# A change to a kernel

A Trainium2 kernel in Tile. Each change is traced through the code before it is run; then its result is given, and at the end why.

## The inputs

The reference program's inputs, by name, type and shape:

~~~text
x: float32 [8, 256, 512]
pos_BxS: int32 [8, 256]
cond_2048: float32 [8, 512]
mask_1x1xSxS_ff0: float32 [1, 1, 256, 256]
L0_cond_ln1_w: float32 [512]
L0_cond_ln1_tw: float32 [512, 512]
L0_cond_ln2_w: float32 [512]
L0_cond_ln2_tw: float32 [512, 512]
L0_cond_Wq: float32 [512, 512]
L0_cond_Wk: float32 [64, 512]
L0_cond_Wv: float32 [64, 512]
L0_cond_Wo: float32 [512, 512]
L0_cond_Wg: float32 [2048, 512]
L0_cond_Wu: float32 [2048, 512]
L0_cond_Wd: float32 [512, 2048]
L1_cond_Wqkv: float32 [1536, 512]
L1_cond_q_bias: float32 [512]
L1_cond_v_bias: float32 [512]
L1_cond_scale_mul_log: float32 [1, 16, 1, 1]
L1_cond_Wproj: float32 [512, 512]
L1_cond_bproj: float32 [512]
L1_cond_Wada: float32 [3072, 512]
L1_cond_bada: float32 [3072]
L1_cond_Wfc1: float32 [2048, 512]
L1_cond_bfc1: float32 [2048]
L1_cond_Wfc2: float32 [512, 2048]
L1_cond_bfc2: float32 [512]
L2_cond_W_ada: float32 [1024, 512]
L2_cond_b_ada: float32 [1024]
L2_cond_Wq: float32 [512, 512]
L2_cond_Wkd: float32 [128, 512]
L2_cond_Wku: float32 [128, 128]
L2_cond_Wvu: float32 [128, 128]
L2_cond_Wo: float32 [512, 512]
L3_cond_W1: float32 [8, 64, 256]
L3_cond_b1: float32 [8, 256]
L3_cond_W2: float32 [8, 256, 64]
L3_cond_b2: float32 [8, 64]
L3_cond_emb_W: float32 [512, 1024]
L3_cond_emb_b: float32 [1024]
L3_cond_ln_g: float32 [512]
L3_cond_ln_b: float32 [512]
L3_cond_out_W: float32 [512, 512]
L3_cond_out_b: float32 [512]
~~~

## The kernel

This version passes the check below. Parts that the changes do not touch are left out, as marked.

~~~python
import math
from contextlib import ExitStack
import numpy as np
import concourse.bacc as bacc
import concourse.bass as bass
import concourse.tile as tile
from concourse import mybir
from concourse.bass_utils import run_bass_kernel_spmd
from concourse.masks import make_identity
F32 = mybir.dt.float32
I32 = mybir.dt.int32
AF = mybir.ActivationFunctionType
# ... lines 13 to 15 left out
P = 128
B, S, D = 8, 256, 512
NT = B * S // P
TB = S // P
KC = D // P
BIG = 3.0e38
BUFS = {"mm": 2, "turn": 2}
MASKED = -1.0e30
VEC = {}
# ... lines 25 to 56 left out
def constants():
    f32 = np.float32
    freqs = (f32(1.0) / f32(10000.0) ** (np.arange(0, 32, 2, dtype=f32) / f32(32))).astype(f32)
    ang = np.arange(S, dtype=f32)[:, None] * freqs[None, :]
    cos = np.cos(ang.astype(np.float64)).astype(f32)
    sin = np.sin(ang.astype(np.float64)).astype(f32)
# ... lines 63 to 65 left out
    hidden = ((np.abs(k - i) > 64) & (k % 64 != 0)) | (k // P > i // P)
    mask = np.where(hidden, f32(MASKED), f32(0.0))
    mask = np.concatenate([mask[:P, :P], mask[P:, :]], 1)
# ... lines 69 to 73 left out
def layout(inputs):
    a = {k: np.asarray(v) for k, v in inputs.items()}
    def t(name):
        return np.ascontiguousarray(a[name].T)
# ... lines 78 to 89 left out
    rows = {
# ... lines 91 to 124 left out
class Program:
    def __init__(self, ctx, tc, d, out):
        self.ctx, self.tc, self.nc, self.d, self.out = ctx, tc, tc.nc, d, out
        self.n = 0
    def pool(self, ctx, name, bufs=1, psum=False):
        return ctx.enter_context(
            self.tc.tile_pool(
                name=name, bufs=bufs, reuse_waits="tile", **({"space": PSUM} if psum else {})
            )
        )
    def t(self, pool, shape, tag, bufs=None, dtype=F32):
        self.n += 1
        bufs = bufs or BUFS.get(tag)
        kw = {} if bufs is None else {"bufs": bufs}
        return pool.tile(list(shape), dtype, tag=tag, name=f"{tag}_{self.n}", **kw)
    def setup(self):
        nc, d, ctx = self.nc, self.d, self.ctx
        self.const = self.pool(ctx, "const")
        self.xp = self.pool(ctx, "xp")
        self.wqkvp = self.pool(ctx, "wqkvp")
        self.wop = self.pool(ctx, "wop")
        self.wbigp = self.pool(ctx, "wbigp")
# ... lines 147 to 151 left out
        self.pos = self.t(c, [P, NT], "pos", dtype=I32)
# ... lines 153 to 155 left out
        self.ident = self.t(c, [P, P], "ident")
        make_identity(nc, self.ident)
        self.neg_half = self.t(c, [P, 32], "neg_half")
# ... lines 159 to 163 left out
        self.mod1 = self.t(c, [P, 16, B], "mod1")
# ... lines 165 to 173 left out
    def v(self, name):
        at, n = VEC[name]
        return self.vec[:, at : at + n]
# ... lines 177 to 184 left out
    def cond_rows(self, ps, w, at, cond):
        m = self.t(ps, [P, D], "mm")
        for k in range(KC):
            for i, c in enumerate(at):
                self.nc.tensor.matmul(
# ... lines 190 to 193 left out
                    stop=(k == KC - 1),
                    skip_group_check=True,
                )
        return m
# ... lines 198 to 204 stand in the diff
            self.copy(i, rows[r, :], m[r, :])
        m = self.t(ps, [P, D], "mm")
        for c in range(KC):
            nc.tensor.transpose(
                m[:, c * P : (c + 1) * P], rows[:, c * P : (c + 1) * P], self.ident
            )
        m = m.rearrange("p (c r) -> p c r", c=KC)
        return [m[:, :, 32 * i : 32 * i + B] for i in range(len(at))]
    def ada_01_load(self):
        self.ada01 = self.t(self.wbigp, [P, KC, 4096], "wbig")
# ... lines 215 to 220 stand in the diff
    def ada_1_load(self):
        for i in range(3):
# ... lines 223 to 227 left out
    def ada_1(self, pool, ps):
        nc = self.nc
        for g in range(2):
            i = ROWS.index("bgamma1") + g
            nc.sync.dma_start(
                self.gammas[32 * g : 32 * g + B, :],
                self.d["rows"][i : i + 1, :].to_broadcast([B, D]),
            )
        m = self.cond_rows(ps, self.ada01, [1024, 1024 + D], self.scondT)
# ... lines 237 to 242 stand in the diff
            mod = self.mod1[:, 4 * i : 4 * i + 4, :]
            by = b[i // 2][:, 4 * (i % 2) : 4 * (i % 2) + 4, :]
            if i < 2:
# ... lines 246 to 251 stand in the diff
        self.load(w[:, :, 1024:2048], "emb_W")
        self.ada23 = w
    def ada_23(self, pool, ps):
        nc = self.nc
        ms = self.modulation(pool, ps, self.ada23, [0, D], self.condT)
        b = self.vb("b_ada")
        nc.vector.scalar_tensor_tensor(
# ... lines 259 to 264 stand in the diff
        nc.vector.scalar_tensor_tensor(
            s[:, 0:4, :], ms[0], 1.0, b[:, 0:4, :], ALU.add, ALU.add
        )
        nc.vector.tensor_tensor(s[:, 4:8, :], ms[1], b[:, 4:8, :], ALU.add)
        nc.vector.tensor_tensor(self.mod3[:, 0:4, :], s[:, 0:4, :], self.vb("ln_g"), ALU.mult)
        nc.vector.tensor_tensor(self.mod3[:, 4:8, :], s[:, 0:4, :], self.vb("ln_b"), ALU.mult)
# ... lines 271 to 296 stand in the diff
                self.nc.vector.tensor_copy(out, in_)
            else:
                self.nc.vector.tensor_scalar(out, in_, scale, None, ALU.mult)
        elif scale is None:
            self.nc.scalar.copy(out, in_)
        else:
            self.nc.scalar.activation(out, in_, AF.Copy, scale=scale)
    def modulated(self, i, out, in_, scale, shift):
        if shift is None:
            self.copy(i, out, in_, scale)
        elif i % 2 == 0:
# ... lines 308 to 314 stand in the diff
            m = self.t(ps, [P, 512], tag)
            for c in range(fit):
                for j, r in enumerate(rows):
                    self.nc.tensor.transpose(
                        m[:, c * per + j * P : c * per + (j + 1) * P],
                        r[:, (c0 + c) * P : (c0 + c + 1) * P],
                        self.ident,
                    )
            for c in range(fit):
                for b in range(per // S):
                    evacuate(
                        c0 + c + b,
                        hT[:, c0 + c, b * S : (b + 1) * S],
                        m[:, c * per + b * S : c * per + (b + 1) * S],
# ... lines 329 to 334 stand in the diff
            try:
                next(steps)
            except StopIteration as end:
                return end.value
# ... lines 339 to 357 stand in the diff
        a = self.t(pool, [P, D], "rope_a", 2)
        b = self.t(pool, [P, D], "rope_b", 2)
        def halves(t):
            return t[:, :w].rearrange("p (h t e) -> p h t e", t=2, e=half)
        def spread(t, s):
            return t[:, s, :].unsqueeze(1).to_broadcast([P, heads, half])
        q, av, bv = halves(in_), halves(a), halves(b)
        for s in range(2):
# ... lines 366 to 373 stand in the diff
        wide = [n * P for n in key_tiles]
# ... lines 375 to 388 stand in the diff
            rows = P // hd
            for j0 in range(0, 4, rows):
                for q in range(TB):
                    for j in range(j0, j0 + rows):
# ... lines 393 to 398 left out
        def softmax(s):
            tot = self.t(pool, [P, 4, TB], "tot", 3)
            inv = self.t(pool, [P, 4, TB], "inv", 3)
# ... lines 402 to 408 stand in the diff
                        low, s[j].rearrange("p (q k) -> p q k", q=TB), AX.X, ALU.max, negate=True
                    )
                for q in range(TB):
                    cols = slice(at[q], at[q] + wide[q])
# ... lines 413 to 419 left out
                    nc.scalar.activation(
                        p[:, cols], src[:, cols], AF.Exp, bias=low[:, q : q + 1], scale=sign,
                        accum_out=tot[:, j, q : q + 1],
                    )
                ps_.append(p)
# ... lines 425 to 443 stand in the diff
            for n, (k, q) in enumerate(pairs):
                nc.tensor.transpose(
                    m[:, n * P : (n + 1) * P],
# ... lines 447 to 455 stand in the diff
                for k in range(TB):
                    mine = [n for n, (kk, q) in enumerate(pairs) if kk == k]
                    q0 = pairs[mine[0]][1]
                    for i in range(per):
                        j = c * per + i
                        nc.tensor.matmul(
                            o[i * hd : (i + 1) * hd, c * S + q0 * P : (c + 1) * S],
                            value(got[b][1], g, j, k),
                            pT[j][:, mine[0] * P : (mine[-1] + 1) * P],
                            start=(k == 0),
# ... lines 466 to 513 stand in the diff
            self.inv_freq.unsqueeze(1).to_broadcast(shape),
# ... lines 515 to 521 stand in the diff
        def less(out, k, c):
            nc.vector.scalar_tensor_tensor(out, k, -c, ang, ALU.mult, ALU.add)
# ... lines 524 to 530 stand in the diff
            (low, LOW[0]), (high, HIGH[3]), (low, LOW[1]), (high, HIGH[4]), (low, LOW[2]),
            (high, HIGH[5]),
        ):
            less(ang, k, c)
        fold = rounded(ang, 2 * math.pi)
# ... lines 536 to 548 stand in the diff
            pool = self.pool(ctx, "a0")
            ps = self.pool(ctx, "a0ps", psum=True)
            for i in range(TB):
# ... lines 552 to 556 left out
            wo = self.t(self.wop, [P, KC, D], "wo")
            self.load(wo, "wo0T")
            for i in range(TB, 2 * TB):
                self.load_x(i)
# ... lines 561 to 575 stand in the diff
                    cs = cos[:, i, 0:1, :].to_broadcast([P, 2, 32])
# ... lines 577 to 589 stand in the diff
                    nc.scalar.copy(v[:, t, :], kv[:, 64:128])
                    kr = self.t(pool, [P, 2, 64], "kr", 2)
# ... lines 592 to 598 stand in the diff
                        nc.tensor.transpose(
                            m[:, c * P : (c + 1) * P], qr[:, c * P : (c + 1) * P], self.ident
                        )
                    self.copy(
                        t, qT[:, :, tok], m.rearrange("p (c q) -> p c q", c=KC), 0.125
                    )
# ... lines 605 to 618 stand in the diff
                    return (
                        lambda q: qT[rows, c, q * P : (q + 1) * P],
                        lambda n: kT[rows, 0:n],
                    )
                got[b] = (scores, v)
            def finish(b, ctxT):
# ... lines 625 to 636 stand in the diff
        views = []
        for i, name in enumerate(names):
            n = self.d[name].shape[0] // P
            view = flat[:, 8192 * i : 8192 * (i + 1)].rearrange("p (k f) -> p k f", k=n)
            self.load(view, name)
            views.append(view)
        self.big = views
    def mlp(self, ps, n_tiles, width, unit, down, h, finish):
        nc = self.nc
        ahead = h(0)
        for c in range(NT // n_tiles):
            hT = ahead
# ... lines 649 to 656 left out
            last = None
            for i in range(n):
# ... lines 659 to 661 left out
                last = a
                if i == 1 and c + 1 < NT // n_tiles:
                    ahead = h(c + 1)
# ... lines 665 to 667 left out
    def layer0_mlp(self):
        nc = self.nc
        with ExitStack() as ctx:
# ... lines 671 to 676 left out
            def h(c):
                return self.h(
                    pool, ps, "tr", range(4 * c, 4 * c + 4), 1e-6, self.mod0, 4, None, rms=True,
                    bufs=2,
                )
            def unit(hT, i):
                cols = slice(i * P, (i + 1) * P)
# ... lines 684 to 692 left out
            def finish(i, o):
                nc.vector.tensor_tensor(self.x[i], self.x[i], o, ALU.add)
# ... lines 695 to 700 left out
    def gamma(self, pool, ps, tag, b, g, pick_tag="pick", pick_bufs=1):
        rows = slice(32 * g, 32 * g + B)
        pick = self.t(pool, [64, P], pick_tag, pick_bufs)[rows, :]
        self.nc.vector.tensor_copy(
            pick, self.ident[rows, 32 * g + b : 32 * g + b + 1].to_broadcast([B, P])
        )
        m = self.t(ps, [P, 512], tag)
        self.nc.tensor.matmul(m, pick, self.gammas[rows, :], start=True, stop=True)
        t = self.t(pool, [P, D], "gamma", 1)
        self.nc.scalar.copy(t, m)
        return t
    def gated(self, pool, x, o, bias, gamma, tag="y", bufs=2):
        nc = self.nc
        y = self.t(pool, [P, D], tag, bufs)
        nc.vector.tensor_tensor(y, o, bias, ALU.add)
        nc.gpsimd.tensor_tensor(y, y, gamma, ALU.mult)
        nc.gpsimd.tensor_tensor(x, x, y, ALU.add)
    def layer1_attention(self):
        nc, d = self.nc, self.d
        with ExitStack() as ctx:
            pool = self.pool(ctx, "a1")
            ps = self.pool(ctx, "a1ps", psum=True)
            w, wo = self.w1qkv, self.w1o
            q_bias = self.row(pool, "q_bias")
            bproj = self.row(pool, "bproj")
            bias = self.t(pool, [P, TB * S], "bias")
# ... lines 727 to 731 left out
            nc.sync.dma_start(sm, d["sm_log"].to_broadcast([P, 16]))
            nc.vector.tensor_scalar(sm, sm, float(np.log(np.float32(100.0))), None, ALU.min)
            nc.scalar.activation(sm, sm, AF.Exp)
            self.load_big("wfc1T", "wfc2T")
            def heads(t):
# ... lines 737 to 768 stand in the diff
                    nc.gpsimd.tensor_tensor(ss, ss, self.neg_half, ALU.pow)
                    nc.gpsimd.tensor_tensor(ss[:, 0:16], ss[:, 0:16], sm, ALU.mult)
# ... lines 771 to 790 stand in the diff
                        lambda q: qT[rows, g, q * P : (q + 1) * P],
                        lambda n: kT[rows, g, 0:n],
# ... lines 793 to 810 stand in the diff
        with ExitStack() as ctx:
            pool = self.pool(ctx, "m1")
            ps = self.pool(ctx, "m1ps", psum=True)
# ... lines 814 to 830 left out
            def finish(i, o):
                b, t = divmod(i, TB)
                if t == 0:
                    gammas[b] = self.gamma(pool, ps, "tr", b, 1)
                self.gated(pool, self.x[i], o, bfc2, gammas[b])
# ... lines 836 to 844 left out
    def layer2(self):
        nc, d = self.nc, self.d
        with ExitStack() as ctx:
            pool = self.pool(ctx, "a2")
            ps = self.pool(ctx, "a2ps", psum=True)
            w, wo = self.w2, self.w2o
# ... lines 851 to 854 left out
            mask = self.t(pool, [P, 384], "mask")
            nc.sync.dma_start(mask, d["mask2"])
            self.load_layer3()
            def project(b, got):
                hT = yield from self.h_steps(
                    pool, ps, "mm", [TB * b, TB * b + 1], 1e-5, self.mod2, 0, 4
# ... lines 861 to 882 stand in the diff
                    )
                    ka, kb = self.rope(pool, kv, cs, sn, 4, 16)
                    nc.scalar.copy(v[:, t, :], kv[:, 128:256])
# ... lines 886 to 892 stand in the diff
                        nc.tensor.transpose(
                            m[:, c * P : (c + 1) * P], qr[:, c * P : (c + 1) * P], self.ident
                        )
                    self.copy(
                        t, qT[:, :, tok], m.rearrange("p (c q) -> p c q", c=KC),
                        1.0 / math.sqrt(32.0),
                    )
# ... lines 900 to 906 stand in the diff
                        lambda q: qT[rows, g, q * P : (q + 1) * P],
                        lambda n: kT[rows, 0:n],
                    )
                got[b] = (scores, v)
            def finish(b, ctxT):
# ... lines 912 to 925 stand in the diff
        self.w3a = w[:, 0:1024].rearrange("p (c f) -> p c f", c=4)
        self.nc.sync.dma_start(self.w3a, self.d["w1"])
# ... lines 928 to 934 left out
    def layer3(self):
        nc = self.nc
        n_tiles = 4
        n_chunks = NT // n_tiles
        b1 = self.v("b1")
        b2 = self.v("b2")
        with ExitStack() as ctx:
            pool = self.pool(ctx, "l3")
            ps = self.pool(ctx, "l3ps", psum=True)
            out_b = self.row(pool, "out_b")
            def turned(c):
                xT = self.t(pool, [P, KC, n_tiles * P], "xT", 1)
                rows = [self.x[n_tiles * c + t] for t in range(n_tiles)]
                self.feature_major(
                    ps, "turn", rows, xT, lambda i, out, in_, k, b: self.copy(i, out, in_)
                )
                return xT
            def hidden(xT, k):
                got = [[], []]
                for f in range(2):
                    ms = [self.t(ps, [P, 512], "h", 4) for _ in range(2)]
                    for j in range(2):
                        rows = slice(64 * j, 64 * j + 64)
                        nc.tensor.matmul(
                            ms[j], self.w3a[rows, k, f * P : (f + 1) * P], xT[rows, k, :],
                            start=True, stop=True,
                        )
                    for j in range(2):
                        e = 2 * k + j
                        g = self.t(pool, [P, 512], "g", 10)
                        nc.scalar.activation(
                            g, ms[j], AF.Gelu, bias=b1[:, 2 * e + f : 2 * e + f + 1]
                        )
                        got[j].append(g)
                return got
            def projected(yT, k, g):
                m = self.t(ps, [P, 512], "yT", 1)
                for f in range(2):
                    for j in range(2):
                        nc.tensor.matmul(
                            m[64 * j : 64 * j + 64, :], self.w3b[:, 2 * k + j, f, :], g[j][f],
# ... lines 976 to 992 stand in the diff
                    m = self.t(ps, [P, 512], "turn")
                    for k in range(KC):
                        nc.tensor.transpose(
                            m[:, k * P : (k + 1) * P], yT[:, k, t * P : (t + 1) * P], self.ident
# ... lines 997 to 1004 stand in the diff
                def evacuate(i, out, in_, k, b):
                    at = b0 + b
                    nc.scalar.activation(
                        out, in_, AF.Silu,
                        bias=self.mod3[:, 4 + k, at : at + 1],
                        scale=self.mod3[:, k, at : at + 1],
                    )
                self.feature_major(ps, "turn", rows, sT, evacuate)
                def out(t):
                    i = n_tiles * c + t
                    o = self.t(ps, [P, 512], "o", 1)
                    self.product(
# ... lines 1017 to 1030 stand in the diff
        self.setup()
        self.layer0_attention()
        self.layer0_mlp()
# ... lines 1034 to 1053 left out
~~~

## The check

Each version is built for the chip and then run in the instruction-level simulator with its race detector on. The run must end, and the outputs must be finite and agree with the reference within bounds. A version can fail by a data race, a semaphore race, a deadlock, NaN or inf, wrong values, a read of memory that it has not written, or a refusal by the build. The simulator fills memory that was never written with NaN and refuses most reads of bytes that still belong to an earlier tile. Tile gives a tile its slot at its first write; tiles of one tag take their slots in the order in which the code first writes them, while other ready work may be reordered; a deadlock over slots is found when the kernel is built. The race detector takes semaphore waits and drains, with what follows from them, as order. Queue order serves between TensorE's matmuls and transposes, except in the row-tile case below; on another engine it does not order a compute instruction's write after an earlier compute instruction's read, whatever the distance. It also counts as data races, when nothing orders them, two engines on one PSUM bank and 32-partition quadrant, reads included; two matmuls from different row tiles of one tiling mode into one bank and quadrant; and two Pool instructions in which different Q7 cores both read or both write the same 16 partitions, the cores being counted from each operand's start partition. A wait on an engine's compute instruction covers its earlier compute instructions. Most reads of SBUF or PSUM bytes last written under another tensor's name are refused, padding included.

## Change 1, to the kernel above

~~~diff
--- before.py
+++ after.py
@@ -198,7 +198,7 @@
     def modulation(self, pool, ps, w, at, cond):
         nc = self.nc
         m = self.cond_rows(ps, w, at, cond)
-        rows = self.t(pool, [P, D], "p", 6)
+        rows = self.t(pool, [P, D], "rows", 1)
         nc.gpsimd.memset(rows, 0.0)
         for i in range(len(at)):
             r = slice(32 * i, 32 * i + B)
@@ -215,6 +215,7 @@
         self.load(self.ada01[:, :, 0:512], "tw1T")
     def ada_0(self, pool, ps, i):
         (m,) = self.modulation(pool, ps, self.ada01, [512 * i], self.condT)
+        yield 3.9
         self.nc.vector.scalar_tensor_tensor(
             self.mod0[:, 4 * i : 4 * i + 4, :], m, 1.0, self.vb(f"ln{i + 1}_w"), ALU.add, ALU.mult
         )
@@ -237,6 +238,7 @@
         for g in range(2):
             r = slice(32 * g, 32 * g + B)
             nc.vector.tensor_tensor(self.gammas[r, :], m[r, :], self.gammas[r, :], ALU.add)
+        yield 3.6
         b = (self.vb("bscale"), self.vb("bshift"))
         ms = self.modulation(pool, ps, self.ada01, [2048 + i * D for i in range(4)], self.scondT)
         for i, m in enumerate(ms):
@@ -246,6 +248,7 @@
                 nc.vector.scalar_tensor_tensor(mod, m, 1.0, by, ALU.add, ALU.add)
             else:
                 nc.vector.tensor_tensor(mod, m, by, ALU.add)
+        yield 4.5
     def ada_23_load(self):
         w = self.t(self.wbigp, [P, KC, 4096], "wbig")
         self.load(w[:, :, 0:1024], "wada2T")
@@ -259,6 +262,7 @@
             self.mod2[:, 0:4, :], ms[0], 1.0, b[:, 0:4, :], ALU.add, ALU.add
         )
         nc.vector.tensor_tensor(self.mod2[:, 4:8, :], ms[1], b[:, 4:8, :], ALU.add)
+        yield 4.0
         ms = self.modulation(pool, ps, self.ada23, [2 * D, 3 * D], self.scondT)
         b = self.vb("emb_b")
         s = self.t(self.const, [P, 8, B], "eo")
@@ -271,26 +275,35 @@
         nc.vector.tensor_tensor(
             self.mod3[:, 4:8, :], self.mod3[:, 4:8, :], s[:, 4:8, :], ALU.add
         )
-    def normed(self, pool, x, eps, rms=False, bufs=4):
-        nc = self.nc
-        st = self.t(pool, [P, 6], "st", 3)
-        mv = self.t(pool, [P, 2], "mv", 3)
-        r = self.t(pool, [P, 1], "r", 3)
-        n = self.t(pool, [P, D], "n", bufs)
-        nc.vector.bn_stats(st, x)
-        nc.vector.bn_aggr(mv, st)
+        yield 4.0
+    def normed(self, pool, xs, eps, rms=False, bufs=4):
+        nc = self.nc
+        n = len(xs)
+        mv = self.t(pool, [P, n, 2], "mv", 2)
+        r = self.t(pool, [P, n], "r", 2)
+        for i, x in enumerate(xs):
+            st = self.t(pool, [P, 6], "st", 3)
+            nc.vector.bn_stats(st, x)
+            nc.vector.bn_aggr(mv[:, i, :], st)
+        mean, var = mv[:, :, 0], mv[:, :, 1]
         if rms:
-            nc.vector.scalar_tensor_tensor(
-                r, mv[:, 0:1], mv[:, 0:1], mv[:, 1:2], ALU.mult, ALU.add
-            )
+            nc.vector.tensor_tensor(r, mean, mean, ALU.mult)
+            nc.vector.tensor_tensor(r, r, var, ALU.add)
             nc.gpsimd.tensor_scalar(r, r, eps, None, ALU.add)
-            nc.gpsimd.tensor_tensor(r, r, self.neg_half[:, 0:1], ALU.pow)
-            nc.gpsimd.tensor_scalar(n, x, r, None, ALU.mult)
         else:
-            nc.gpsimd.tensor_scalar(r, mv[:, 1:2], eps, None, ALU.add)
-            nc.gpsimd.tensor_tensor(r, r, self.neg_half[:, 0:1], ALU.pow)
-            nc.gpsimd.tensor_scalar(n, x, mv[:, 0:1], r, ALU.subtract, ALU.mult)
-        return n
+            nc.gpsimd.tensor_scalar(r, var, eps, None, ALU.add)
+        nc.gpsimd.tensor_tensor(r, r, self.neg_half[:, 0:n], ALU.pow)
+        rows = []
+        for i, x in enumerate(xs):
+            y = self.t(pool, [P, D], "n", bufs)
+            if rms:
+                nc.vector.tensor_scalar(y, x, r[:, i : i + 1], None, ALU.mult)
+            else:
+                nc.vector.tensor_scalar(
+                    y, x, mv[:, i, 0:1], r[:, i : i + 1], ALU.subtract, ALU.mult
+                )
+            rows.append(y)
+        return rows
     def copy(self, i, out, in_, scale=None):
         if i % 2 == 0:
             if scale is None:
@@ -308,7 +321,10 @@
             self.nc.vector.tensor_scalar(out, in_, scale, shift, ALU.mult, ALU.add)
         else:
             self.nc.scalar.activation(out, in_, AF.Identity, bias=shift, scale=scale)
-    def feature_major(self, ps, tag, rows, hT, evacuate):
+    def feature_major(self, *args):
+        for _ in self.feature_major_steps(*args):
+            pass
+    def feature_major_steps(self, ps, tag, rows, hT, evacuate):
         per = min(len(rows) * P, 512)
         fit = 512 // per
         for c0 in range(0, KC, fit):
@@ -329,6 +345,7 @@
                         c0 + c,
                         b,
                     )
+            yield 0.43
     def h(self, *args, **kw):
         steps = self.h_steps(*args, **kw)
         while True:
@@ -339,19 +356,24 @@
     def h_steps(self, pool, ps, tag, tiles, eps, mod, scale_at, shift_at, rms=False, bufs=1,
                 n_bufs=None):
         n_bufs = n_bufs or len(tiles)
-        rows = [self.normed(pool, self.x[i], eps, rms, n_bufs) for i in tiles]
-        yield
+        rows = self.normed(pool, [self.x[i] for i in tiles], eps, rms, n_bufs)
+        yield None
         hT = self.t(pool, [P, KC, len(tiles) * P], "hT", bufs)
         b0 = tiles[0] // TB
         def evacuate(i, out, in_, c, b):
             scale = mod[:, scale_at + c, b0 + b : b0 + b + 1]
             shift = None if shift_at is None else mod[:, shift_at + c, b0 + b : b0 + b + 1]
             self.modulated(i, out, in_, scale, shift)
-        self.feature_major(ps, tag, rows, hT, evacuate)
+        yield from self.feature_major_steps(ps, tag, rows, hT, evacuate)
         return hT
-    def product(self, out, lhsT, rhs, n=KC):
+    def product(self, *args):
+        for _ in self.product_steps(*args):
+            pass
+    def product_steps(self, out, lhsT, rhs, n=KC):
         for k in range(n):
             self.nc.tensor.matmul(out, lhsT(k), rhs(k), start=(k == 0), stop=(k == n - 1))
+            if k % 2 == 1:
+                yield 2 * 0.853 * out.shape[-1] / 512
     def rope(self, pool, in_, cos, sin, heads, half):
         nc = self.nc
         w = heads * 2 * half
@@ -366,8 +388,8 @@
             nc.vector.tensor_tensor(av[:, :, s, :], q[:, :, s, :], spread(cos, s), ALU.mult)
             nc.vector.tensor_tensor(bv[:, :, s, :], q[:, :, 1 - s, :], spread(sin, s), ALU.mult)
         return a[:, :w], b[:, :w]
-    def attend(self, pool, ps, n_groups, hd, project, value, finish, key_tiles=(2, 2), biased=None,
-               offset=None):
+    def attend(self, pool, ps, n_groups, hd, project, value, finish, work, key_tiles=(2, 2),
+               biased=None, offset=None, extra=None, scaled_by_act=()):
         nc = self.nc
         per = P // hd
         nch = 4 // per
@@ -375,14 +397,25 @@
         at = [0, wide[0]]
         total = sum(wide)
         pairs = [(k, q) for k in range(TB) for q in range(TB) if k < key_tiles[q]]
-        back, got = [], {}
-        ctx = {}
-        def some(n):
-            while n > 0 and back:
-                if next(back[0], back) is back:
-                    back.pop(0)
-                else:
-                    n -= 1
+        queue, got, ctx = [], {}, {}
+        credit = 0.0
+        def some(us):
+            nonlocal credit
+            credit += us
+            while credit > 0 and queue:
+                try:
+                    did = next(queue[0])
+                except StopIteration:
+                    queue.pop(0)
+                    continue
+                if did is not None:
+                    credit -= did
+                elif us < 1e6:
+                    break
+        def rest():
+            nonlocal credit
+            some(1e9)
+            credit = 0.0
         def scored(b, g):
             lhs_rhs = [got[b][0](g, j) for j in range(4)]
             s = [self.t(ps, [P, 512], "sc", 4) for _ in range(4)]
@@ -402,7 +435,7 @@
             lows = self.t(pool, [P, 4, TB], "low", 3)
             ps_ = []
             for j in range(4):
-                p = self.t(pool, [P, total], "p", 6)
+                p = self.t(pool, [P, total], "p", 8)
                 low = lows[:, j, :]
                 if biased is None:
                     nc.vector.tensor_reduce(
@@ -425,19 +458,13 @@
                 if j % 2 == 1:
                     nc.vector.reciprocal(inv[:, j - 1 : j + 1, :], tot[:, j - 1 : j + 1, :])
                     for i in (j - 1, j):
-                        by = inv[:, i, :]
-                        if i % 2 == 0 and wide[0] == wide[1]:
-                            view = ps_[i].rearrange("p (q k) -> p q k", q=TB)
-                            nc.gpsimd.tensor_tensor(
-                                view, view, by.unsqueeze(2).to_broadcast([P, TB, wide[0]]),
-                                ALU.mult,
-                            )
-                            continue
                         for q in range(TB):
-                            cols = slice(at[q], at[q] + wide[q])
-                            nc.vector.tensor_scalar(
-                                ps_[i][:, cols], ps_[i][:, cols], by[:, q : q + 1], None, ALU.mult
-                            )
+                            y = ps_[i][:, at[q] : at[q] + wide[q]]
+                            by = inv[:, i, q : q + 1]
+                            if i in scaled_by_act:
+                                nc.scalar.activation(y, y, AF.Copy, scale=by)
+                            else:
+                                nc.vector.tensor_scalar(y, y, by, None, ALU.mult)
             return ps_
         def turned(j, p):
             m = self.t(ps, [P, 512], "pT", 2)
@@ -447,9 +474,7 @@
                     p[:, at[q] + k * P : at[q] + (k + 1) * P],
                     self.ident,
                 )
-            pT = self.t(pool, [P, total], "pTs", 4)
-            self.copy(j, pT, m[:, :total])
-            return pT
+            self.copy(j, p, m[:, :total])
         def weighted(b, g, pT):
             o = self.t(ps, [P, 512], "mm")
             for c in range(nch):
@@ -466,48 +491,58 @@
                             stop=(k == TB - 1),
                             skip_group_check=True,
                         )
-            out = ctx[b][:, g * nch : (g + 1) * nch, :]
+            out = self.t(pool, [P, nch, S], "ctxT", n_groups * 3 // 2)
             in_ = o[:, : nch * S].rearrange("p (c q) -> p c q", c=nch)
             if offset is None:
                 self.copy(g, out, in_)
             else:
                 self.modulated(g, out, in_, 1.0, offset[:, g : g + 1])
-        back.append(project(0, got))
-        some(1000)
-        back.append(project(1, got))
+            ctx.setdefault(b, []).append(out)
+        def outcome(b):
+            tiles = ctx.pop(b)
+            return finish(b, lambda k, t: tiles[k // nch][:, k % nch, t * P : (t + 1) * P])
+        queue.append(project(0, got))
+        rest()
         last = None
         for i in range(B * n_groups + 1):
+            ahead = None
             if i < B * n_groups:
                 b, g = divmod(i, n_groups)
                 if g == 0:
-                    some(1000)
-                    ctx[b] = self.t(pool, [P, KC, S], "ctxT", 1)
+                    rest()
+                    todo = work[1] if b > 0 else 0.0
+                    if b + 1 < B:
+                        queue.append(project(b + 1, got))
+                        todo += work[0]
+                    if extra is not None and extra(b) is not None:
+                        more, us = extra(b)
+                        queue.append(more)
+                        todo += us
+                    quantum = todo / (3 * n_groups)
                 ahead = (b, g, softmax(scored(b, g)))
-                if g > 0:
-                    some(1)
+            if last is None:
+                some(3 * quantum)
             else:
-                ahead = None
-            if last is not None:
-                b, g, ps_ = last
-                pT = []
+                b, g, pT = last
                 for j in range(4):
-                    pT.append(turned(j, ps_[j]))
-                    some(16 // n_groups // 4 if j % 2 == 0 else 1)
+                    turned(j, pT[j])
+                    if j % 2 == 1:
+                        some(quantum)
                 weighted(b, g, pT)
-                some(1)
                 if g == n_groups - 1:
-                    back.append(finish(b, ctx.pop(b)))
+                    queue.insert(0, outcome(b))
                     got.pop(b)
-                    if b + 2 < B:
-                        back.append(project(b + 2, got))
+                some(quantum)
             last = ahead
-        some(1000)
-    def angles(self, pool, tmp):
-        nc = self.nc
-        shape = [P, NT, 32]
-        pos = self.t(tmp, [P, NT], "posf")
-        nc.vector.tensor_copy(pos, self.pos)
-        ang = self.t(tmp, shape, "p", 6)
+        rest()
+    def angles(self, tmp, cos, sin, tiles):
+        nc = self.nc
+        n = tiles.stop - tiles.start
+        shape = [P, n, 32]
+        cos, sin = cos[:, tiles], sin[:, tiles]
+        pos = self.t(tmp, [P, n], "posf")
+        nc.vector.tensor_copy(pos, self.pos[:, tiles])
+        ang = self.t(tmp, [P, NT, 32], "p", 8)[:, 0:n]
         nc.vector.tensor_tensor(
             ang,
             pos.unsqueeze(2).to_broadcast(shape),
@@ -515,7 +550,7 @@
             ALU.mult,
         )
         def rounded(of, period):
-            k = self.t(tmp, shape, "p", 6)
+            k = self.t(tmp, [P, NT, 32], "p", 8)[:, 0:n]
             nc.vector.tensor_scalar(k, of, 1.0 / period, ROUND, ALU.mult, ALU.add)
             nc.vector.tensor_scalar(k, k, ROUND, None, ALU.subtract)
             return k
@@ -524,7 +559,7 @@
         high = rounded(ang, PERIOD)
         for c in HIGH[:3]:
             less(ang, high, c)
-        rest = self.t(tmp, shape, "p", 6)
+        rest = self.t(tmp, [P, NT, 32], "p", 8)[:, 0:n]
         less(rest, high, sum(HIGH[3:]))
         low = rounded(rest, 2 * math.pi)
         for k, c in (
@@ -536,13 +571,10 @@
         less(ang, fold, LOW[0])
         less(ang, fold, LOW[1] + LOW[2])
         nc.vector.tensor_scalar(ang, ang, PI_BELOW, -PI_BELOW, ALU.min, ALU.max)
-        cos = self.t(pool, [P, NT, 1, 32], "cos0")
-        sin = self.t(pool, [P, NT, 2, 32], "sin0")
         nc.scalar.activation(sin[:, :, 1, :], ang, AF.Sin)
         nc.scalar.activation(sin[:, :, 0, :], ang, AF.Sin, scale=-1.0)
         nc.scalar.activation(rest, ang, AF.Abs)
         nc.scalar.activation(cos[:, :, 0, :], rest, AF.Sin, bias=self.half_pi, scale=-1.0)
-        return cos, sin
     def layer0_attention(self):
         nc = self.nc
         with ExitStack() as ctx:
@@ -561,15 +593,20 @@
             self.ada_1_load()
             for i in range(2 * TB, NT):
                 self.load_x(i)
-            cos, sin = self.angles(pool, pool)
-            self.ada_0(pool, ps, 0)
+            cos = self.t(pool, [P, NT, 1, 32], "cos0")
+            sin = self.t(pool, [P, NT, 2, 32], "sin0")
+            self.angles(pool, cos, sin, slice(0, TB))
+            for _ in self.ada_0(pool, ps, 0):
+                pass
             def project(b, got):
                 hT = yield from self.h_steps(
                     pool, ps, "mm", [TB * b, TB * b + 1], 1e-6, self.mod0, 0, None, rms=True
                 )
                 qT = self.t(pool, [P, KC, S], "qT", 2)
                 kT = self.t(pool, [P, S], "kT", 2)
-                v = self.t(pool, [P, TB, 64], "v", 2)
+                v = self.t(pool, [P, TB, 64], "v", 3)
+                if b == 0:
+                    self.angles(pool, cos, sin, slice(TB, NT))
                 turn = []
                 for t in range(TB):
                     i = TB * b + t
@@ -577,13 +614,14 @@
                     sn = sin[:, i, :, :]
                     tok = slice(t * P, (t + 1) * P)
                     q = self.t(ps, [P, 512], "mm")
-                    self.product(q, lambda k: hT[:, k, tok], lambda k: w[:, k, 0:512])
+                    yield from self.product_steps(
+                        q, lambda k: hT[:, k, tok], lambda k: w[:, k, 0:512]
+                    )
                     qa, qb = self.rope(pool, q, cs, sn, 8, 32)
                     qr = self.t(pool, [P, D], "qr", 2)
                     nc.gpsimd.tensor_tensor(qr, qa, qb, ALU.add)
-                    yield
                     kv = self.t(ps, [P, 512], "mm")
-                    self.product(
+                    yield from self.product_steps(
                         kv[:, 0:128], lambda k: hT[:, k, tok], lambda k: w[:, k, 512:640]
                     )
                     ka, kb = self.rope(pool, kv, cs, sn, 1, 32)
@@ -592,7 +630,6 @@
                     for s in range(2):
                         nc.gpsimd.tensor_tensor(kr[:, s, :], ka, kb, ALU.add)
                     turn.append((t, tok, qr, kr))
-                    yield
                 for t, tok, qr, kr in turn:
                     m = self.t(ps, [P, 512], "mm")
                     for c in range(KC):
@@ -605,14 +642,7 @@
                     m = self.t(ps, [P, 512], "mm")
                     nc.tensor.transpose(m[:, :P], kr.rearrange("p s e -> p (s e)"), self.ident)
                     self.copy(t + 1, kT[:, tok], m[:, :P])
-                    yield
-                if b == 0:
-                    self.ada_1(pool, ps)
-                    self.ada_0(pool, ps, 1)
-                    self.ada_23_load()
-                if b == 1:
-                    self.ada_23(pool, ps)
-                    self.load_big("wgT", "wuT")
+                    yield 0.53
                 def scores(g, j):
                     c, i = divmod(4 * g + j, 2)
                     rows = slice(64 * i, 64 * i + 64)
@@ -625,12 +655,22 @@
                 for t in range(TB):
                     x = self.x[TB * b + t]
                     o = self.t(ps, [P, 512], "mm")
-                    self.product(
-                        o, lambda k: ctxT[:, k, t * P : (t + 1) * P], lambda k: wo[:, k, :]
+                    yield from self.product_steps(
+                        o, lambda k: ctxT(k, t), lambda k: wo[:, k, :]
                     )
                     nc.vector.tensor_tensor(x, x, o, ALU.add)
-                    yield
-            self.attend(pool, ps, 2, 64, project, lambda v, g, j, k: v[:, k, :], finish)
+            def conditions(b):
+                if b == 0:
+                    yield from self.ada_1(pool, ps)
+                    yield from self.ada_0(pool, ps, 1)
+                    self.ada_23_load()
+                else:
+                    yield from self.ada_23(pool, ps)
+                    self.load_big("wgT", "wuT")
+            self.attend(
+                pool, ps, 2, 64, project, lambda v, g, j, k: v[:, k, :], finish, (10.5, 6.8),
+                extra=lambda b: {0: (conditions(0), 12.0), 2: (conditions(2), 8.0)}.get(b),
+            )
     def load_big(self, *names):
         w = self.t(self.wbigp, [P, KC, 4096], "wbig")
         flat = w.rearrange("p k f -> p (k f)")
@@ -737,32 +777,41 @@
                 return t.rearrange("p (h e) -> p h e", e=32)
             def project(b, got):
                 hT = yield from self.h_steps(
-                    pool, ps, "mm", [TB * b, TB * b + 1], 1e-6, self.mod1, 0, 8, n_bufs=3
+                    pool, ps, "mm", [TB * b, TB * b + 1], 1e-6, self.mod1, 0, 8, n_bufs=4
                 )
                 qT = self.t(pool, [P, KC, S], "qT", 2)
                 kT = self.t(pool, [P, KC, S], "kT", 2)
-                v = self.t(pool, [P, TB, D], "v", 2)
-                turn = []
+                def part(t, i):
+                    m = self.t(ps, [P, 512], "mm")
+                    yield from self.product_steps(
+                        m,
+                        lambda k: hT[:, k, t * P : (t + 1) * P],
+                        lambda k: w[:, k, i * D : (i + 1) * D],
+                    )
+                    return m
+                def turned(t, y, yT, at):
+                    m = self.t(ps, [P, 512], "mm")
+                    for c in range(KC):
+                        nc.tensor.transpose(
+                            m[:, c * P : (c + 1) * P], y[:, c * P : (c + 1) * P], self.ident
+                        )
+                    self.copy(
+                        t + at, yT[:, :, t * P : (t + 1) * P],
+                        m.rearrange("p (c q) -> p c q", c=KC),
+                    )
+                ready = []
                 for t in range(TB):
-                    tok = slice(t * P, (t + 1) * P)
-                    def part(i):
-                        m = self.t(ps, [P, 512], "mm")
-                        self.product(
-                            m, lambda k: hT[:, k, tok], lambda k: w[:, k, i * D : (i + 1) * D]
-                        )
-                        return m
                     ss = self.t(pool, [P, 32], "ss", 2)
-                    sq = self.t(pool, [P, D], "n", 3)
-                    q = part(0)
-                    qs = self.t(pool, [P, D], "qs", 2)
+                    q = yield from part(t, 0)
+                    qs = self.t(pool, [P, D], "qk", 4)
                     nc.vector.tensor_tensor(qs, q, q_bias, ALU.add)
+                    sq = self.t(pool, [P, D], "n", 4)
                     nc.scalar.activation(sq, qs, AF.Square)
                     nc.vector.tensor_reduce(ss[:, 0:16], heads(sq), AX.X, ALU.add)
-                    yield
-                    k_ = part(1)
-                    ks = self.t(pool, [P, D], "ks", 2)
+                    k_ = yield from part(t, 1)
+                    ks = self.t(pool, [P, D], "qk", 4)
                     nc.scalar.copy(ks, k_)
-                    sq = self.t(pool, [P, D], "n", 3)
+                    sq = self.t(pool, [P, D], "n", 4)
                     nc.scalar.activation(sq, ks, AF.Square)
                     nc.vector.tensor_reduce(ss[:, 16:32], heads(sq), AX.X, ALU.add)
                     nc.gpsimd.tensor_scalar(ss, ss, 1e-24, None, ALU.max)
@@ -771,20 +820,20 @@
                     for y, at in ((qs, 0), (ks, 16)):
                         by = ss[:, at : at + 16].unsqueeze(2).to_broadcast([P, 16, 32])
                         nc.gpsimd.tensor_tensor(heads(y), heads(y), by, ALU.mult)
-                    yield
-                    vp = part(2)
+                    ready.append((qs, ks))
+                v = self.t(pool, [P, TB, D], "v", 2)
+                for t in range(TB):
+                    vp = yield from part(t, 2)
                     self.copy(t, v[:, t, :], vp)
-                    turn.append((t, tok, qs, ks))
-                    yield
-                for t, tok, qs, ks in turn:
-                    for y, yT, at in ((qs, qT, 0), (ks, kT, 1)):
-                        m = self.t(ps, [P, 512], "mm")
-                        for c in range(KC):
-                            nc.tensor.transpose(
-                                m[:, c * P : (c + 1) * P], y[:, c * P : (c + 1) * P], self.ident
-                            )
-                        self.copy(t + at, yT[:, :, tok], m.rearrange("p (c q) -> p c q", c=KC))
-                        yield
+                    if t == 0:
+                        turned(0, ready[0][0], qT, 0)
+                        yield 0.43
+                        turned(0, ready[0][1], kT, 1)
+                        yield 0.43
+                turned(1, ready[1][0], qT, 0)
+                yield 0.43
+                turned(1, ready[1][1], kT, 1)
+                yield 0.43
                 def scores(g, j):
                     rows = slice(32 * j, 32 * j + 32)
                     return (
@@ -793,18 +842,19 @@
                     )
                 got[b] = (scores, v)
             def finish(b, ctxT):
-                gamma = self.gamma(pool, ps, "mm", b, 0, "n", 3)
+                gamma = self.gamma(pool, ps, "mm", b, 0, "n", 4)
+                yield 0.85
                 for t in range(TB):
                     o = self.t(ps, [P, 512], "mm")
-                    self.product(
-                        o, lambda k: ctxT[:, k, t * P : (t + 1) * P], lambda k: wo[:, k, :]
-                    )
-                    self.gated(pool, self.x[TB * b + t], o, bproj, gamma, "n", 3)
-                    yield
+                    yield from self.product_steps(
+                        o, lambda k: ctxT(k, t), lambda k: wo[:, k, :]
+                    )
+                    self.gated(pool, self.x[TB * b + t], o, bproj, gamma, "n", 4)
             def value(v, g, j, k):
                 return v[:, k, (4 * g + j) * 32 : (4 * g + j + 1) * 32]
             self.attend(
-                pool, ps, 4, 32, project, value, finish, biased=bias, offset=self.v("v_bias")
+                pool, ps, 4, 32, project, value, finish, (23.0, 7.7), biased=bias,
+                offset=self.v("v_bias"),
             )
     def layer1_mlp(self):
         nc = self.nc
@@ -861,22 +911,24 @@
                 )
                 qT = self.t(pool, [P, KC, S], "qT", 2)
                 kT = self.t(pool, [P, S], "kT", 2)
-                v = self.t(pool, [P, TB, P], "v", 2)
+                v = self.t(pool, [P, TB, P], "v", 3)
                 m = self.t(ps, [P, 512], "mm")
-                self.product(m[:, :S], lambda k: w[:, k, 512:640], lambda k: hT[:, k, :])
+                yield from self.product_steps(
+                    m[:, :S], lambda k: w[:, k, 512:640], lambda k: hT[:, k, :]
+                )
                 cT = self.t(pool, [P, S], "cT", 2)
                 nc.scalar.copy(cT, m[:, :S])
-                yield
                 turn = []
                 for t in range(TB):
                     cs, sn = rope[:, t, 0, :, :], rope[:, t, 1, :, :]
                     tok = slice(t * P, (t + 1) * P)
                     q = self.t(ps, [P, 512], "mm")
-                    self.product(q, lambda k: hT[:, k, tok], lambda k: w[:, k, 0:512])
+                    yield from self.product_steps(
+                        q, lambda k: hT[:, k, tok], lambda k: w[:, k, 0:512]
+                    )
                     qa, qb = self.rope(pool, q, cs, sn, 16, 16)
                     qr = self.t(pool, [P, D], "qr", 2)
                     nc.gpsimd.tensor_tensor(qr, qa, qb, ALU.add)
-                    yield
                     kv = self.t(ps, [P, 512], "mm")
                     nc.tensor.matmul(
                         kv[:, 0:256], cT[:, tok], w[:, 0, 640:896], start=True, stop=True
@@ -886,7 +938,7 @@
                     kr = self.t(pool, [P, P], "kr", 2)
                     nc.gpsimd.tensor_tensor(kr, ka, kb, ALU.add)
                     turn.append((t, tok, qr, kr))
-                    yield
+                    yield 0.43
                 for t, tok, qr, kr in turn:
                     m = self.t(ps, [P, 512], "mm")
                     for c in range(KC):
@@ -900,7 +952,7 @@
                     m = self.t(ps, [P, 512], "mm")
                     nc.tensor.transpose(m[:, :P], kr, self.ident)
                     self.copy(t + 1, kT[:, tok], m[:, :P])
-                    yield
+                    yield 0.53
                 def scores(g, j):
                     rows = slice(32 * j, 32 * j + 32)
                     return (
@@ -912,14 +964,13 @@
                 for t in range(TB):
                     x = self.x[TB * b + t]
                     o = self.t(ps, [P, 512], "mm")
-                    self.product(
-                        o, lambda k: ctxT[:, k, t * P : (t + 1) * P], lambda k: wo[:, k, :]
+                    yield from self.product_steps(
+                        o, lambda k: ctxT(k, t), lambda k: wo[:, k, :]
                     )
                     nc.vector.tensor_tensor(x, x, o, ALU.add)
-                    yield
             self.attend(
                 pool, ps, 4, 32, project, lambda v, g, j, k: v[:, k, j * 32 : (j + 1) * 32],
-                finish, key_tiles=(1, 2), biased=mask,
+                finish, (11.3, 6.8), key_tiles=(1, 2), biased=mask, scaled_by_act=(3,),
             )
     def load_layer3(self):
         w = self.t(self.wbigp, [P, KC, 4096], "wbig").rearrange("p k f -> p (k f)")
@@ -976,17 +1027,6 @@
                             start=(f == 0), stop=(f == 1), skip_group_check=True,
                         )
                 nc.vector.tensor_scalar(yT[:, k, :], m, b2[:, k : k + 1], None, ALU.add)
-            def experts(xT, between):
-                yT = self.t(pool, [P, KC, n_tiles * P], "yT", 1)
-                last = hidden(xT, 0)
-                for k in range(1, 4):
-                    ahead = hidden(xT, k)
-                    projected(yT, k - 1, last)
-                    between(k - 1)
-                    last = ahead
-                projected(yT, 3, last)
-                between(3)
-                return yT
             def back(yT):
                 ys = []
                 for t in range(n_tiles):
@@ -997,8 +1037,8 @@
                         )
                     y = self.t(pool, [P, D], "y", n_tiles)
                     self.copy(t, y, m)
-                    ys.append(self.normed(pool, y, 1e-5))
-                return ys
+                    ys.append(y)
+                return self.normed(pool, ys, 1e-5)
             def styled(c, rows):
                 sT = self.t(pool, [P, KC, n_tiles * P], "sT", 1)
                 b0 = c * n_tiles // TB
@@ -1017,14 +1057,35 @@
                         o, lambda k: sT[:, k, t * P : (t + 1) * P], lambda k: self.w3o[:, k, :]
                     )
                     z = self.t(pool, [P, D], "z", 3)
-                    nc.vector.tensor_tensor(z, o, out_b, ALU.add)
-                    nc.gpsimd.tensor_tensor(z, z, self.x[i], ALU.add)
+                    nc.vector.tensor_tensor(z, o, self.x[i], ALU.add)
                     nc.sync.dma_start(self.out[i * P : (i + 1) * P, :], z)
                 return out
-            out = lambda t: None
+            rows, out = None, None
             for c in range(n_chunks):
                 xT = turned(c)
-                out = styled(c, back(experts(xT, out)))
+                for t in range(n_tiles):
+                    x = self.x[n_tiles * c + t]
+                    nc.gpsimd.tensor_tensor(x, x, out_b, ALU.add)
+                yT = self.t(pool, [P, KC, n_tiles * P], "yT", 1)
+                g0 = hidden(xT, 0)
+                g1 = hidden(xT, 1)
+                projected(yT, 0, g0)
+                if rows is not None:
+                    out = styled(c - 1, rows)
+                g2 = hidden(xT, 2)
+                projected(yT, 1, g1)
+                if out is not None:
+                    out(0)
+                    out(1)
+                g3 = hidden(xT, 3)
+                projected(yT, 2, g2)
+                if out is not None:
+                    out(2)
+                projected(yT, 3, g3)
+                if out is not None:
+                    out(3)
+                rows = back(yT)
+            out = styled(n_chunks - 1, rows)
             for t in range(n_tiles):
                 out(t)
     def run(self):
~~~

### Trace

1. The diff, in order.
 - `modulation`: `rows` leaves tag "p" for "rows", 1 buffer.
 - `ada_0`, `ada_1` and `ada_23` become generators. `ada_0` holds its "mm" tile across a yield.
 - `normed` takes a list: `mv` is [P,n,2], `r` is [P,n], and the scaling moves from Pool to Vector.
 - `feature_major` and `product` gain step forms that yield a cost.
 - `attend`: credit scheduler; "p" 8; "pTs" gone, the transposed block is copied back into `p`; "ctxT" split per group with `n_groups*3//2` buffers; scaling on Vector or ScalarE.
 - `angles`: works on tile ranges, in two calls.
 - Layers 0 and 2: `v` 3. Layer 1: "n" 4, "qk" 4, `v` written late.
 - Layer 3: expert chain interleaved with `styled(c - 1)`; `out_b` is added into `x`.

2. Tag "rows": `memset` fills all [P,D], copies fill rows 32i..32i+7, and four transposes read it. The next call writes after those reads in code, so one slot rotates. In `ada_0`, `m` is read after `yield 3.9`; its reader needs only `mod0` and `vec`. Closed.

3. Are all generators drained before their results are used? `ada_0(…, 0)` is looped out before `project(0)`. `conditions(0)` is queued at b=0 and drained at the latest by `rest()` at b=1, g=0; `conditions(2)` at the latest at b=3. `layer0_mlp` reads `mod0[4:8]` and the gate weights after that. `extra(b)` is called twice, but unstarted generators emit nothing. Inside `conditions(0)`, `ada_23_load` takes the single "wbig" slot after every read of `ada01` is in the code. Closed.

4. `normed`: for n=2, `bn_aggr` writes `mv[:, 0, :]` and `mv[:, 1, :]`, each [P,2]. `mean` and `var` are stride-2 views of written bytes. `neg_half` is 32 wide and n is at most 4. The rms value is mean²+var+eps as before. Vector takes two fp32 [P,1] scalars, which the Trainium skill's VectorE page allows when their dtypes match. Pool touches only SBUF. Closed.

5. `angles`: the first call covers tiles 0 and 1, the second 2 to 15. `project(0)` issues the second before its rope reads. Views `[:, 0:n]` write and read the same n columns. "p" tiles of one call: `ang`, `high`, `rest`, `low`, `fold`, so no more than 5 of 8, before any softmax. Closed.

6. Can `self.copy(j, p, m[:, :total])` lose data? The transposes read all blocks of `p` into `m`, and the copy reads `m`, so it follows them. Layer 2 has total 384 and pairs (0,0), (0,1), (1,1), giving 3×128 columns. `weighted` indexes by pair number, matching that layout. Live "p": 4 from `last` plus 4 from `ahead` equals 8. The next four come after `weighted` has read the old four. Lines 413 to 419 are left out; the printed lines show no further "p" tile. Closed as far as printed.

7. `v` slots: in iteration (b+1,0), `some(quantum)` runs `project(b+2)` before `weighted(b,last)`. Layer 0, middle trip: quantum 17.3/6 = 2.88. The first call stops on `yield None`. The second has 5.77: 0.43, 0.43, 1.71, 1.71, then kv 0.43 twice with `v` written, then 1.71, ending at -1.05. Versions b, b+1 and b+2 are live: three slots of three. Layer 1 writes `v` only after five products, 17.1 of cost against two quanta of 2.56, so two slots serve. `qT` and `kT` of b have all readers issued by `scored(b,last)`. Closed.

8. "mm", 2 slots: after that trip `project` holds a half-summed q. `finish(b)` gets 1.83: k 0-1, then k 2-3, stopping at -1.58 with o0 unread. In the next iteration, the first call adds o0 and starts o1; the second ends o1 and the rest of q's matmuls. `weighted` then needs one slot beside q: two live. In other trips two partial products might stand when `weighted` asks. Their remaining matmuls and readers need no new "mm" tile, so they are ready work that may be placed first. `start` clears bits in its own bank only, per the Trainium skill's PSUM page, and each tile has its own bank. Banks: sc 4 + pT 2 + mm 2 = 8. Closed, with the reorder as the premise.

9. "ctxT", last batch, smallest quanta. Layer 1: 6 slots, 4 held by b=6, so (7,2) needs finish(6) past its reads. Quantum 7.7/12 = 0.642. Credit gathers on the empty queue too, so 11 calls give 7.06 before `weighted(7,2)`. Costs 0.85+3×1.706 = 5.97 leave 1.09, so the fourth pair is issued: all reads in code. Layer 0: 3 slots, (7,1), 5×1.133 = 5.67 against 5.12: issued. Layer 2: 11×0.567 = 6.23 against 5.12: issued. Earlier batches have larger quanta and `finish` stands at the queue front. Closed.

10. Layer 1 tags: "n" holds two rows until `feature_major_steps` ends, then a short-lived `sq`; `finish` adds one or two. "qk" holds qs and ks for two t: 4. `gamma` has one finish at a time. `pick` reads only its written rows. The final `rest()` drains everything.

11. Layer 3: "g" peaks at 8 of 10. `x += out_b` comes after `turned(c)` reads x, so the experts see the old x and `z = o + x` includes the bias once. `styled(c-1)` reads the four "n" tiles before `back` of chunk c rewrites them; `sT` is rewritten after `out(3)` of the chunk before. The last chunk is styled after the loop. Banks: h 4 + turn 2 + yT 1 + o 1 = 8.

12. Space per partition, layer 0: "p" +4 KiB, "pTs" -8, "ctxT" +2, "rows" +2, `v` +0.5: about +0.5 KiB. Layer 1: +4 -8 +2 +2 = 0. Layer 2: +3 -6 +2 +1 = 0. Growth is small and the full total cannot be formed from the printed lines.

13. `scaled_by_act` uses AF.Copy with a [P,1] scale, an operand form the ScalarE page permits; in place, same view. Left-out callers of `product` and `normed` cannot be judged.

14. Weighing: no fault followed from a step. The riskiest new access is the per-group "ctxT" write in the last batch while `finish` lags, closed by `queue.insert(0, outcome(b))` and the credit count. The remaining risks are slot cycles on "mm" and an unseen space margin. A pass is forecast.

Verdict before the run: it passes the check (chance of passing: 80 in 100).

### Result

The version passed the check. It also gave the right result on a Trainium2 chip.

## Why change 1 passed

A near version deadlocked:

~~~text
DeadlockException: Deadlock detected!
Tile p_140_561 (needed by I-562, InstMemset from kernel.py::202) is waiting for a slot of tag 'p' of pool 'a0' (bufs=8); all of that tag's slots are held by p_106_401, p_107_405, p_108_414, p_109_418, p_89_344, p_90_348, p_91_357, p_92_361.
Tile wbig_149_613 (needed by I-614, InstDMACopy from kernel.py::173) is waiting for a slot of tag 'wbig' of pool 'wbigp' (bufs=1); all of that tag's slots are held by wbig_30_118.
Tile wqkv_611_2516 (needed by I-2517, InstDMACopy from kernel.py::173) is waiting for a slot of tag 'wqkv' of pool 'wqkvp' (bufs=1); all of that tag's slots are held by wqkv_31_120.
[cut]
~~~

From that version to this one:

~~~diff
--- before.py
+++ after.py
@@ -199,5 +199,5 @@
         nc = self.nc
         m = self.cond_rows(ps, w, at, cond)
-        rows = self.t(pool, [P, D], "p", 8)
+        rows = self.t(pool, [P, D], "rows", 1)
         nc.gpsimd.memset(rows, 0.0)
         for i in range(len(at)):
~~~

The place most likely to break is tag "p" in pool a0. `softmax` gives each group four tiles with `p = self.t(pool, [P, total], "p", 8)`. While `weighted` for one group is pending, the next group's four are already in use, so 4 + 4 = 8 of 8. `conditions(0)` runs through `some(quantum)` in that window and calls `modulation`.

The near version took `rows` from "p". Its message shows the `memset` tile p_140_561 waiting while p_89 to p_92 and p_106 to p_109 hold all eight. The names differ by 17: 11 tiles per group from `scored` and `softmax` plus 6 from `normed`. The holders are therefore groups (0,0) and (0,1).

The likely cycle is this. (0,0)'s tiles are freed only by the matmuls of `weighted`. Those write an "mm" tile that comes later in the code than modulation's "mm" tiles. These need `rows` before they can be read or written, and there are only two slots. The rule that first writes of one tag keep code order comes from the check's text. The wbig wait is likely downstream: `ada_23_load` needs `ada01` released.

`rows = self.t(pool, [P, D], "rows", 1)` cuts the cycle: its slot depends only on the previous modulation's transposes, which are earlier in the code.

The trace in hindsight. The forecast was right, but its reasons cover this risk only in part. Step 6 counted "p" at eight of eight, and step 1 noted that `rows` had left that tag. Neither joined the two, and step 14 called "ctxT" the riskiest.

Step 7 is false in "ending at -1.05": 5.77 - 0.86 - 3.41 - 0.85 - 1.71 gives about -1.06. Step 8 carries the slip into "1.83" and "-1.58", which should be about 1.82 and -1.59; the order it traces is unchanged.

Step 9 is false in "(7,1), 5×1.133 = 5.67": eight calls precede `weighted` for (7,1), giving 9.07. Five precede (7,0), which takes the free third slot. The conclusion stands.

Step 8's "ready work that may be placed first" was a premise, and it never traced `conditions`. Steps 6, 12 and 13 leaned on left-out lines. The pass settles the slot and space doubts for this build.

To carry over. When a generator's work is interleaved with a loop whose live tiles already fill a tag, check whether any helper it calls draws on that tag before the code that frees a slot, and whether that freeing code waits behind the helper on another tag.
